# A change to a kernel

A Trainium2 kernel in raw Bass. Each change is traced through the code before it is run; then its result is given, and at the end why.

## The inputs

From the reference program:

~~~python
kernel_name = 'mk_adaln_ffn_d1_seqx_r8_3f3190'
~~~

The reference program's inputs, by name, type and shape:

~~~text
x: float32 [8, 256, 128]
cond_8: float32 [8, 8]
L0_cond_skill_gate: float32 [8, 128, 512]
L0_cond_skill_up: float32 [8, 128, 512]
L0_cond_skill_down: float32 [8, 512, 128]
L0_cond_shared_gate: float32 [128, 512]
L0_cond_shared_up: float32 [128, 512]
L0_cond_shared_down: float32 [512, 128]
L0_ffn_shared_w1: float32 [256, 128]
L0_ffn_shared_w2: float32 [128, 256]
L0_ffn_expert_w1: float32 [8, 256, 128]
L0_ffn_expert_w2: float32 [8, 128, 256]
L0_ffn_router_w: float32 [8, 128]
L0_ffn_ln_gamma: float32 [128]
L0_ffn_ln_beta: float32 [128]
~~~

## The kernel

This version passes the check below. Parts that the changes do not touch are left out, as marked.

~~~python
from contextlib import ExitStack
import concourse.bass as bass
from concourse import mybir
P = 128
ALU = mybir.AluOpType
ACT = mybir.ActivationFunctionType
F32 = mybir.dt.float32
F16 = mybir.dt.float16
U32 = mybir.dt.uint32
AX = mybir.AxisListType.X
WS = 256.0
LN_EPS = 1e-5
MIN_SCALE = 1e-5
def span(start, size):
    return slice(start, start + size) if isinstance(start, int) else bass.ds(start, size)
def moe_adaln_ffn(nc, x, cond, g_w, u_w, d_w, sg_w, su_w, sd_w, fs1, fs2, fe1, fe2, router, gamma, beta, out):
    B, S, D = x.shape
    E, _, I = g_w.shape
    NE, F, _ = fe1.shape
    assert (B, S, D, E, I, NE, F) == (8, 256, P, 8, 512, 8, 256)
    T = B * S
    BT = 2 * S
    NB = T // BT
    NT = BT // P
    NJ = S // P
    W = 3 * I
    SH = E
    NF = NE + 1
    FC = F // P
    TW = 2 * F
    K2 = 2
    CH = FC * NF
    DOWN_LAG = 3
    GROUPS = NB + 1
    Y_LAG = 4
    mask_dram = nc.dram_tensor("mask_scratch", (NB, NE * BT), F16, kind="Internal").ap()
    with ExitStack() as ctx:
        def sb(name, shape, dt=F32):
            return ctx.enter_context(nc.sbuf_tensor(name, shape, dt))
        def sem(name):
            return ctx.enter_context(nc.semaphore(name))
        ident = sb("ident", [P, P])
# ... lines 43 to 59 left out
        raw = region[:, 0:3 * W].rearrange("p (s w) -> p s w", s=3)
        mask_sb = region[:, :].bitcast(F16)
        w16 = sb("w16", [P, (E + 1) * 2 * W], F16)
        f1_raw = sb("f1_raw", [P, NF * F])
        f2_raw = sb("f2_raw", [P, NF * F])
        sum1 = sb("sum1", [P, NF * FC])
        sum2 = sb("sum2", [P, NF])
        sc1 = sb("sc1", [P, NF * FC])
        sc2 = sb("sc2", [P, NF])
        hs1 = sb("hs1", [P, 2, NF * FC])
        hs2 = sb("hs2", [P, 2, NF])
        abs_junk = sb("abs_junk", [P, 2 * TW], F16)
        above = sb("above", [P, TW], F16)
        below = sb("below", [P, TW], F16)
        tern = sb("tern", [P, NF * TW], F16)
        ternT = sb("ternT", [P, NF * TW], F16)
        sc2T = sb("sc2T", [NE, P])
# ... lines 77 to 87 left out
        h16 = sb("h16", [P, 2, T], F16)
# ... lines 89 to 102 left out
        hm = w16_old[:, 0:3, :, BT:2 * BT]
# ... lines 104 to 106 left out
        def bank(name):
            return ctx.enter_context(nc.psum_tensor(name, [P, 512], F32))
# ... lines 109 to 112 left out
        ps_b = bank("ps_b")
# ... lines 114 to 127 left out
        whi_done = sem("whi_done")
        wlo_done = sem("wlo_done")
# ... lines 130 to 133 left out
        gu_done = sem("gu_done")
# ... lines 135 to 148 left out
        hlo_done = sem("hlo_done")
# ... lines 150 to 158 left out
        mask_in = sem("mask_in")
        abs_done = sem("abs_done")
        sc_step = sem("sc_step")
        thr_done = sem("thr_done")
        tstep = sem("tstep")
        tern_done = sem("tern_done")
        ternT_done = sem("ternT_done")
        ternT_copied = sem("ternT_copied")
        hm_done = sem("hm_done")
        z_done = sem("z_done")
# ... lines 169 to 181 left out
        ONE_AHEAD = dict(pe=[logits_done, routeT_done, yT_done], act=[gateT_done, yg_copied],
                         dve=[out_taken, hlo_done, route_done, ysum_done, out_ready])
        block = ctx.enter_context(nc.Block())
        def w_cols(e, part, col):
            return span(e * (2 * W) + (part * W + col), P)
        def w_hi(e, col, size):
            return span(e * (2 * W) + col, size)
        def w_lo(e, col, size):
            return span(e * (2 * W) + (W + col), size)
        def spread(ap, n):
            return ap.unsqueeze(2).broadcast_to([P, ap.shape[1], n])
        def act_hi(c):
            return c % 3 != 2
        def act_hi_count(c):
            return sum(act_hi(m) for m in range(c + 1))
        ACT_HIS, DVE_HIS = act_hi_count(CH - 1), CH - act_hi_count(CH - 1)
# ... lines 198 to 203 left out
            def load_expert(e, slot):
                sp.dma_start(raw[:, slot, 0:I], g_w[e]).then_inc(expert_in[slot], 16)
                sp.dma_start(raw[:, slot, I:2 * I], u_w[e]).then_inc(expert_in[slot], 16)
                sp.dma_start(raw[:, slot, 2 * I:W].rearrange("p (c d) -> p c d", d=D),
                             d_w[e].rearrange("(c p) d -> p c d", p=P)).then_inc(expert_in[slot], 16)
# ... lines 209 to 235 left out
        def _(pe):
            for ahead in ONE_AHEAD["pe"]:
                pe.sem_inc(ahead, 1)
            def gate_up(q, e, batch):
                half, xs = q % 2, span(batch * S, S)
                for bank_, base in ((ps_gate[half], 0), (ps_up[half], I)):
                    for m in range(2):
                        col = base + (2 * half + m) * P
                        dst = bank_[:, m * S:(m + 1) * S]
                        pe.matmul(dst, w16[:, w_cols(e, 0, col)], x16[:, 0, xs], start=True, stop=False)
                        pe.matmul(dst, w16[:, w_cols(e, 0, col)], x16[:, 1, xs], start=False, stop=False)
                        last = pe.matmul(dst, w16[:, w_cols(e, 1, col)], x16[:, 0, xs], start=False, stop=True)
                last.then_inc(gu_done, 1)
# ... lines 249 to 265 left out
            def shared_turn(i, first):
                for q in range(4):
                    if q == 0:
                        pe.wait_ge(xlo_done, i + 1)
                    if first and q == 0:
                        pe.wait_ge(wlo_done, 1)
                    if first and q == 1:
                        pe.wait_ge(rt_copied, 1)
                    if not first or q >= 2:
                        pe.wait_ge(prod_done, i * 4 + (q - 1))
                    gate_up(q, SH, i * 2 + q // 2)
                    d = q - DOWN_LAG
                    if first and d < 0:
                        continue
                    pe.wait_ge(alo_done, i * 4 + (d + 1))
                    if d % 2 == 0:
                        if first:
                            pe.wait_ge(xlo_done, 2)
                        else:
                            pe.wait_ge(out_taken, i * 2 + d // 2)
                    down(d, SH, ps_out[(d % 4) // 2][:, 0:S], d % 2 == 0, d % 2 == 1)
# ... lines 287 to 289 left out
            def tern_transpose(group):
                for k, f in enumerate(group):
                    for m in range(TW // P):
                        last = pe.transpose(ps_b16[:, k * TW + m * P:k * TW + (m + 1) * P],
                                            tern[:, span(f * TW + m * P, P)], ident16[:, :])
                last.then_inc(ternT_done, 1)
            def to_tokens(n):
                pe.wait_ge(out_taken, n * 2 + (B + 3))
                for t in range(NT):
                    last = pe.transpose(ps_a[:, t * P:(t + 1) * P], c_sb[:, t * P:(t + 1) * P], ident[:, :])
                last.then_inc(t1_done, 1)
            def to_features(n):
                pe.wait_ge(norm_done, n + 1)
                for t in range(NT):
                    last = pe.transpose(ps_a[:, t * P:(t + 1) * P], norm[:, t, :], ident[:, :])
                last.then_inc(t2_done, 1)
            def logits(n, groups_copied):
                pe.wait_ge(ternT_copied, groups_copied)
                pe.wait_ge(h_done, n + 1)
                for t in range(NT):
                    last = pe.matmul(ps_b[:, t * NE:(t + 1) * NE], h_sb[:, t * P:(t + 1) * P], routerT[:, :],
                                     start=True, stop=True)
                last.then_inc(logits_done, 1)
            def route_transpose(n):
                pe.wait_ge(route_done, n + 2)
                for t in range(NT):
                    last = pe.transpose(ps_b[:, t * P:(t + 1) * P], route[:, t, :], ident[:, :])
                last.then_inc(routeT_done, 1)
            def chosen_turn(i, first=False, norming=True, routing=True):
                def chosen(turn, unit):
                    at = top_i[0:1, span(turn * 16 + (unit // 2 * 8 + unit % 2), 1)]
                    return pe.value_load(at, min_val=0, max_val=E - 1)
                here = [chosen(i, unit) for unit in range(4)]
                before = [SH, SH] if first else [chosen(i - 1, 2), chosen(i - 1, 3)]
                for q in range(8):
                    pe.wait_ge(prod_done, i * 8 + (2 * B + q - 1))
                    gate_up(q, here[q // 2], i * 2 + q // 4)
                    if q == 0 and norming:
                        if routing:
                            pe.wait_ge(gateT_done, i - 1)
                        pe.wait_ge(tern_done, i)
                        tern_transpose([i * 2 - 2, i * 2 - 1])
                    if q == 1 and routing:
                        to_features(i - 2)
                    if q == 3 and routing:
                        logits(i - 2, i)
                    if q == 5 and norming:
                        to_tokens(i - 1)
                    if q == 6 and routing:
                        route_transpose(i - 2)
                    d = q - DOWN_LAG
                    pe.wait_ge(alo_done, i * 8 + (2 * B + d + 1))
                    if first and d < 0:
                        if d % 2 == 0:
                            pe.wait_ge(out_taken, B + d // 2)
                        down(d, SH, ps_out[(d % 4) // 2][:, 0:S], d % 2 == 0, d % 2 == 1)
                    else:
                        if d % 4 == 0:
                            pe.wait_ge(out_taken, i * 2 + (B + d // 4))
                        e = here[d // 2] if d >= 0 else before[(d % 4) // 2]
                        down(d, e, ps_out[(d % 8) // 4][:, 0:S], d % 4 == 0, d % 4 == 3)
# ... lines 351 to 399 left out
            def ffn_turn(k, first):
                for c in range(CH):
                    f = c // FC
                    if not first or c >= 3:
                        pe.wait_ge(silu_done, k * CH + (c - 2))
                    elif c != 1:
                        pe.wait_ge(prod_done, 4 * B + 2 * B - (c == 0))
                    if first and c % FC == 0:
                        pe.wait_ge(ternT_copied, f // 2 + 1)
                    if c == 0:
                        pe.wait_ge(hlo_done, k + 2)
                    elif c % FC == 0:
                        pe.wait_ge(hm_done, k * NE + f)
                    first_layer(k, c)
                    if first and c < 3:
                        d = c + 5
                        pe.wait_ge(alo_done, 4 * B + 2 * B - 3 + c + 1)
                        down(d, (last_e0 if d == 5 else last_e), ps_out[1][:, 0:S], False, d == 7)
                    if not first and c == 0:
                        pe.wait_ge(out_taken, 2 * B + 1)
                        pe.wait_ge(yg_copied, k)
                        gate_product(k - 1)
                    if not first and c == 8:
                        pe.wait_ge(out_ready, k)
                        y_transpose(k - 1)
                    if first:
                        if c == 0:
                            pe.wait_ge(gateT_done, 3)
                            pe.wait_ge(tern_done, 4)
                            tern_transpose([6, 7])
                        if c == 1:
                            to_features(2)
                        if c == 3:
                            logits(2, 4)
                        if c == 5:
                            to_tokens(3)
                        if c == 7:
                            route_transpose(2)
                        if c == 9:
                            pe.wait_ge(gateT_done, 4)
                            pe.wait_ge(tern_done, 5)
                            pe.wait_ge(thr_done, GROUPS)
                            pe.transpose(ps_b[0:NE, 2 * P:3 * P], sc2[:, 1:NF], ident[:, :])
                            tern_transpose([8])
                        if c == 10:
                            to_features(3)
                        if c == 12:
                            logits(3, 5)
                        if c == 16:
                            route_transpose(3)
                    if not first or c >= Y_LAG:
                        second_layer_turn(k, c, first)
# ... lines 452 to 461 left out
        def _(act):
# ... lines 463 to 476 left out
            for part in range(3):
# ... lines 478 to 480 left out
                if part == 0:
                    for n in range(NB):
                        act.wait_ge(xt_done, n + 1)
                        act.activation(x16[:, 0, n * BT:(n + 1) * BT], x_bank[n][:, :],
                                       ACT.Copy).then_inc(xhi_done, 1)
            act.wait_ge(rt_ready, 1)
            act.activation(routerT[:, :], ps_up[1][:, 0:NE], ACT.Copy).then_inc(rt_copied, 1)
            def gelu(q):
                act.activation(g_sb[:, q % 2, :], ps_gate[q % 2][:, :], ACT.Gelu_apprx_tanh,
                               scale=1.0 / WS).then_inc(gelu_done, 1)
            def act_part_hi(q):
                act.activation(a16[:, q % 4, 0, :], a_sb[:, q % 2, :], ACT.Copy).then_inc(ahi_done, 1)
            def expert_hi(slot, e, loads):
                act.wait_ge(expert_in[slot], loads)
                act.activation(w16[:, w_hi(e, 0, W)], raw[:, slot, :], ACT.Copy, scale=WS).then_inc(whi_done, 1)
            def shared_turn(i, first):
                for q in range(4):
                    act.wait_ge(gu_done, i * 4 + (q + 1))
                    if not first or q >= 2:
                        act.wait_ge(prod_done, i * 4 + (q - 1))
                    gelu(q)
                    if not first or q >= 1:
                        act.wait_ge(prod_done, i * 4 + q)
                        if not first:
                            act.wait_ge(down_done, i * 4 + (q - 3))
                        act_part_hi(q - 1)
                    if q % 2 == 1:
                        expert_hi(q // 2, i * 2 + q // 2, i * 48 + 48)
            shared_turn(0, True)
            with act.Fori(1, B // 2) as i:
                shared_turn(i, False)
            def abs_sums(g, group):
                act.wait_ge(thr_done, g)
                for k, f in enumerate(group):
                    junk = abs_junk[:, k * TW:(k + 1) * TW]
                    for c in range(FC):
                        act.activation(junk[:, c * P:(c + 1) * P], f1_raw[:, span(f * (FC * P) + c * P, P)], ACT.Abs,
                                       accum_out=sum1[:, span(f * FC + c, 1)])
                    last = act.activation(junk[:, F:TW], f2_raw[:, span(f * F, F)], ACT.Abs,
                                          accum_out=sum2[:, span(f, 1)])
                last.then_inc(abs_done, 1)
            def copy_ternT(g, group):
                act.wait_ge(ternT_done, g + 1)
                act.activation(ternT[:, span(group[0] * TW, len(group) * TW)], ps_b16[:, 0:len(group) * TW],
                               ACT.Copy).then_inc(ternT_copied, 1)
            def features(n):
                act.wait_ge(t2_done, n + 1)
                act.wait_ge(logits_done, n + 1)
                act.wait_ge(hlo_done, n + 1)
                act.activation(h_sb[:, :], ps_a[:, :], ACT.Identity, bias=beta_sb[:, :],
                               scale=gamma_sb[:, :]).then_inc(h_done, 1)
                act.wait_ge(h_done, n + 1)
                act.activation(h16[:, 0, span(n * BT, BT)], h_sb[:, :], ACT.Copy).then_inc(hhi_done, 1)
            def half_tanh(n):
                act.wait_ge(ldif_done, n + 1)
                act.wait_ge(route_done, n + 1)
                act.activation(lth[:, :, :], ldif[:, :, :], ACT.Tanh, scale=0.5).then_inc(tanh_done, 1)
            def copy_route(n):
                act.wait_ge(routeT_done, n + 2)
                act.activation(maskT[:, span(n * BT, BT)], ps_b[0:NE, :], ACT.Copy).then_inc(maskT_done, 1)
                act.activation(gateT[:, span(n * BT, BT)], ps_b[32:32 + NE, :], ACT.Copy).then_inc(gateT_done, 1)
            def chosen_turn(i, norming=True, routing=True):
                for q in range(8):
                    act.wait_ge(gu_done, i * 8 + (2 * B + q + 1))
                    act.wait_ge(prod_done, i * 8 + (2 * B + q - 1))
                    gelu(q)
                    act.wait_ge(prod_done, i * 8 + (2 * B + q))
                    act.wait_ge(down_done, i * 8 + (2 * B + q - 4))
                    act_part_hi(q - 1)
                    if q == 1 and norming:
                        copy_ternT(i - 1, [i * 2 - 2, i * 2 - 1])
                    if q == 2 and routing:
                        features(i - 2)
                    if q == 3:
                        abs_sums(i, [i * 2, i * 2 + 1])
                    if q == 4 and routing:
                        half_tanh(i - 2)
                    if q == 7 and routing:
                        copy_route(i - 2)
            act.wait_ge(small_in, 48)
            act.wait_ge(ffn_in, 64)
            chosen_turn(0, norming=False, routing=False)
            chosen_turn(1, routing=False)
            with act.Fori(2, NB) as i:
                chosen_turn(i)
            def chunk_hi(k, c, m, early):
                if act_hi(m % CH):
                    act.wait_ge(silu_done, k * CH + (m + 1))
                    if not early:
                        act.wait_ge(y_done, k * CH + (m - 5))
                    act.activation(s16[:, m % 6, 0, :], s_sb[m % 3], ACT.Copy).then_inc(shi_act, 1)
            def ffn_turn(k, first):
                for c in range(CH):
                    act.wait_ge(z_done, k * CH + (c + 1))
                    if not first or c >= 3:
                        act.wait_ge(slo_done, k * CH + (c - 2))
                    f = c // FC
                    act.activation(s_sb[c % 3], z_bank[c % 3][:, :], ACT.Silu,
                                   scale=sc1[:, f * FC + c % FC:f * FC + c % FC + 1]).then_inc(silu_done, 1)
                    if not first or c >= 1:
                        chunk_hi(k, c, c - 1, first and c < 7)
                    if not first and c == 1:
                        act.wait_ge(yg_done, k)
                        act.wait_ge(ysum_done, k)
                        act.activation(y_gate, ps_out[1][:, :], ACT.Copy).then_inc(yg_copied, 1)
                    if c == 7:
                        act.wait_ge(y_done, k * CH + FC)
                        act.wait_ge(ysum_done, k + 1)
                        act.activation(y_shared, ps_ys[:, :], ACT.Copy,
                                       scale=sc2[:, 0:1]).then_inc(ys_taken, 1)
                    if first:
                        if c == 1:
                            copy_ternT(3, [6, 7])
                        if c == 3:
                            features(2)
                        if c == 5:
                            half_tanh(2)
                        if c == 8:
                            copy_route(2)
                        if c == 10:
                            copy_ternT(4, [8])
                            act.activation(sc2T[:, :], ps_b[0:NE, 2 * P:3 * P], ACT.Copy).then_inc(ternT_copied, 1)
                        if c == 11:
                            features(3)
                        if c == 14:
                            half_tanh(3)
                        if c == 17:
                            copy_route(3)
            act.wait_ge(prod_done, 6 * B)
            act.wait_ge(down_done, 6 * B - 4)
            act_part_hi(7)
            abs_sums(4, [8])
            act.wait_ge(thr_done, 4)
            ffn_turn(0, True)
            with act.Fori(1, NB) as k:
                ffn_turn(k, False)
            chunk_hi(NB, 0, -1, False)
            act.wait_ge(yg_done, NB)
            act.wait_ge(ysum_done, NB)
            act.activation(y_gate, ps_out[1][:, :], ACT.Copy).then_inc(yg_copied, 1)
        @block.vector
        def _(dve):
# ... lines 623 to 638 left out
            def weight_lo(e, slot, col, size):
                return dve.scalar_tensor_tensor(out=w16[:, w_lo(e, col, size)], in0=raw[:, slot, col:col + size],
                                                scalar=WS, in1=w16[:, w_hi(e, col, size)],
                                                op0=ALU.mult, op1=ALU.subtract)
# ... lines 643 to 651 left out
            def product(q, weight):
                dve.scalar_tensor_tensor(out=a_sb[:, q % 2, :], in0=g_sb[:, q % 2, :], scalar=weight,
                                         in1=ps_up[q % 2][:, :], op0=ALU.mult, op1=ALU.mult).then_inc(prod_done, 1)
            def act_part_lo(q):
                dve.tensor_tensor(a16[:, q % 4, 1, :], a_sb[:, q % 2, :], a16[:, q % 4, 0, :],
                                  ALU.subtract).then_inc(alo_done, 1)
            def take_shared(u, half, cols_at):
                dve.wait_ge(down_done, u * 2 + 2)
                dve.tensor_scalar(shared[:, span(cols_at, S)], ps_out[half][:, 0:S], 1.0 / (WS * WS), None,
                                  ALU.mult).then_inc(out_taken, 1)
            def shared_turn(i, first):
                for q in range(4):
                    dve.wait_ge(gelu_done, i * 4 + (q + 1))
                    if not first or q >= 2:
                        dve.wait_ge(alo_done, i * 4 + (q - 1))
                    product(q, 1.0)
                    if q % 2 == 1:
                        if not first:
                            take_shared(i * 2 + (q // 2 - 2), q // 2, i * (2 * S) + (q // 2 - 2) * S)
                        e = i * 2 + q // 2
                        dve.wait_ge(whi_done, e + 4)
                        weight_lo(e, q // 2, 0, W).then_inc(wlo_done, 1)
            shared_turn(0, True)
            with dve.Fori(1, B // 2) as i:
                shared_turn(i, False)
            def take_batch(n, b):
                dve.wait_ge(down_done, n * 8 + (2 * B + 4 * b + 4))
                if b == 0:
                    dve.wait_ge(t1_done, n)
                dve.scalar_tensor_tensor(out=c_sb[:, b * S:(b + 1) * S], in0=ps_out[b][:, 0:S],
                                         scalar=1.0 / (WS * WS), in1=shared[:, span(n * BT + b * S, S)],
                                         op0=ALU.mult, op1=ALU.add).then_inc(out_taken, 1)
            def statistics(n):
                dve.wait_ge(t1_done, n + 1)
                for t in range(NT):
                    last = dve.bn_stats(stats[:, t, :], ps_a[:, t * P:(t + 1) * P])
                last.then_inc(st_step, 1)
                dve.wait_ge(st_step, n * 3 + 1)
                dve.tensor_tensor(msum[:, :], stats[:, :, 1], stats[:, :, 4], ALU.add)
                dve.tensor_tensor(mdif[:, :], stats[:, :, 1], stats[:, :, 4], ALU.subtract)
                dve.tensor_tensor(m2[:, :], stats[:, :, 2], stats[:, :, 5], ALU.add).then_inc(st_step, 1)
                dve.wait_ge(st_step, n * 3 + 2)
                dve.tensor_scalar(mean[:, :], msum[:, :], 0.5, None, ALU.mult)
                dve.scalar_tensor_tensor(out=mdif2[:, :], in0=mdif[:, :], scalar=0.25, in1=mdif[:, :],
                                         op0=ALU.mult, op1=ALU.mult)
                dve.tensor_scalar(m2[:, :], m2[:, :], 1.0 / D, LN_EPS, ALU.mult, ALU.add).then_inc(st_step, 1)
                dve.wait_ge(st_step, n * 3 + 3)
                dve.wait_ge(rstd_done, n)
                dve.tensor_tensor(var_e[:, :], m2[:, :], mdif2[:, :], ALU.add).then_inc(var_done, 1)
            def normalise(n):
                dve.wait_ge(rstd_done, n + 1)
                dve.wait_ge(t2_done, n)
                for t in range(NT):
                    last = dve.tensor_scalar(norm[:, t, :], ps_a[:, t * P:(t + 1) * P], mean[:, t:t + 1],
                                             rstd[:, t:t + 1], ALU.subtract, ALU.mult)
                last.then_inc(norm_done, 1)
            def h_lo(n):
                dve.wait_ge(hhi_done, n + 1)
                dve.tensor_tensor(h16[:, 1, span(n * BT, BT)], h_sb[:, :], h16[:, 0, span(n * BT, BT)],
                                  ALU.subtract).then_inc(hlo_done, 1)
            RS = 9
            def choose(n):
                lg = ps_b[:, 0:NT * NE].rearrange("p (t e) -> p t e", e=NE)
                dve.wait_ge(logits_done, n + 2)
                dve.tensor_reduce(lmax[:, :], lg, AX, ALU.max).then_inc(rstep, 1)
                dve.wait_ge(rstep, n * RS + 1)
                dve.tensor_tensor(ldif[:, :, :], lg, spread(lmax[:, :], NE), ALU.subtract).then_inc(ldif_done, 1)
                dve.wait_ge(ldif_done, n + 1)
                dve.scalar_tensor_tensor(out=score[:, :, :], in0=ldif[:, :, :], scalar=0.0, in1=rank_desc[:, :, :],
                                         op0=ALU.is_ge, op1=ALU.mult).then_inc(rstep, 1)
                dve.wait_ge(rstep, n * RS + 2)
                dve.tensor_reduce(smax[:, :], score[:, :, :], AX, ALU.max).then_inc(rstep, 1)
                dve.wait_ge(rstep, n * RS + 3)
                dve.wait_ge(routeT_done, n + 1)
                dve.tensor_tensor(route[:, :, 0:NE], score[:, :, :], spread(smax[:, :], NE),
                                  ALU.is_equal).then_inc(rstep, 1)
            def gates(n):
# ... lines 729 to 740 left out
                dve.tensor_tensor(route[:, :, 32:32 + NE], route[:, :, 0:NE], spread(prob[:, :], NE),
                                  ALU.mult).then_inc(route_done, 1)
            def thresholds(g, f, size):
                one, two = span(f * FC, size * FC), span(f, size)
                dve.wait_ge(abs_done, g + 1)
                dve.tensor_scalar(sc1[:, one], sum1[:, one], 1.0 / D, MIN_SCALE, ALU.mult, ALU.max)
                dve.tensor_scalar(sc2[:, two], sum2[:, two], 1.0 / F, MIN_SCALE, ALU.mult,
                                  ALU.max).then_inc(sc_step, 1)
                dve.wait_ge(sc_step, g + 1)
                for sign in range(2):
                    dve.tensor_scalar(hs1[:, sign, one], sc1[:, one], 0.5 - sign, None, ALU.mult)
                    last = dve.tensor_scalar(hs2[:, sign, two], sc2[:, two], 0.5 - sign, None, ALU.mult)
                last.then_inc(thr_done, 1)
            def chosen_turn(i, first=False, norming=True, routing=True):
                for q in range(8):
                    dve.wait_ge(gelu_done, i * 8 + (2 * B + q + 1))
                    dve.wait_ge(alo_done, i * 8 + (2 * B + q - 1))
                    product(q, mix_w[:, span(i * 4 + (q // 4 * 2 + q // 2 % 2), 1)])
                    if not first or q >= 1:
                        dve.wait_ge(ahi_done, i * 8 + (2 * B + q))
                        dve.wait_ge(down_done, i * 8 + (2 * B + q - 4))
                        act_part_lo(q - 1)
                    if first and q in (1, 3):
                        take_shared(B - 2 + q // 2, q // 2, (B - 2 + q // 2) * S)
                    if q == 2 and routing:
                        h_lo(i - 2)
                    if q == 3 and norming:
                        take_batch(i - 1, 1)
                    if q == 4:
                        thresholds(i, i * 2, 2)
                        if routing:
                            choose(i - 2)
                    if q == 5 and norming:
                        statistics(i - 1)
                    if q == 5 and routing:
                        gates(i - 2)
                    if q == 7:
                        take_batch(i, 0)
                        if norming:
                            normalise(i - 1)
            dve.wait_ge(pick, 2 * B + 4)
            dve.wait_ge(const_done, 1)
            chosen_turn(0, first=True, norming=False, routing=False)
            chosen_turn(1, routing=False)
            with dve.Fori(2, NB) as i:
                chosen_turn(i)
            def mask_tokens(k, f):
                mask = mask_sb[:, span(k * (NE * BT) + (f - 1) * BT, BT)].unsqueeze(1).broadcast_to([P, 2, BT])
                dve.tensor_tensor(hm[:, f % 3, :, :], h16[:, :, span(k * BT, BT)], mask,
                                  ALU.mult).then_inc(hm_done, 1)
            def chunk_parts(k, m, early):
                his = act_hi_count(m)
                if not early:
                    dve.wait_ge(y_done, k * CH + (m - 5))
                if act_hi(m % CH):
                    dve.wait_ge(shi_act, k * ACT_HIS + his)
                else:
                    dve.wait_ge(silu_done, k * CH + (m + 1))
                    dve.tensor_copy(s16[:, m % 6, 0, :], s_sb[m % 3]).then_inc(shi_dve, 1)
                    dve.wait_ge(shi_dve, k * DVE_HIS + (m + 1 - his))
                dve.tensor_tensor(s16[:, m % 6, 1, :], s_sb[m % 3], s16[:, m % 6, 0, :],
                                  ALU.subtract).then_inc(slo_done, 1)
# ... lines 803 to 810 left out
            def finish(n):
                dve.wait_ge(yT_done, n + 2)
                dve.wait_ge(out_stored, n * 16 + 16)
                dve.tensor_tensor(out_sb, ps_a[:, :], x_tok[:, span(n * BT, BT)],
                                  ALU.add).then_inc(out_ready, 1)
            def ffn_turn(k, first):
                dve.wait_ge(mask_in, k * 16 + 16)
                for c in range(CH):
                    f = c + 1 if c < 2 else c // 2 + 2
                    if f <= NE and (c < 2 or c % 2 == 0):
                        if f > 3:
                            dve.wait_ge(z_done, k * CH + (f - 2) * FC)
                        elif not first:
                            dve.wait_ge(z_done, k * CH)
                        mask_tokens(k, f)
                    if first and c == 0:
                        dve.wait_ge(ahi_done, 6 * B)
                        dve.wait_ge(down_done, 6 * B - 4)
                        act_part_lo(7)
                    if not first or c >= 1:
                        chunk_parts(k, c - 1, first and c < 7)
                    if not first and c == 4:
                        add_y(k - 1)
                    if not first and c == 10:
                        finish(k - 1)
                    if first:
                        if c == 1:
                            thresholds(4, 8, 1)
                        if c == 3:
                            h_lo(2)
                            take_batch(3, 1)
                        if c == 4:
                            choose(2)
                        if c == 6:
                            gates(2)
                            statistics(3)
                        if c == 8:
                            normalise(3)
                        if c == 11:
                            h_lo(3)
                        if c == 13:
                            choose(3)
                        if c == 15:
                            gates(3)
# ... lines 855 to 861 left out
        def _(pool):
# ... lines 863 to 872 left out
            def shared_turn(i, first):
                for q in range(4):
                    pool.wait_ge(ahi_done, i * 4 + (q + 1))
                    if not first:
                        pool.wait_ge(down_done, i * 4 + (q - 3))
                    pool.tensor_tensor(a16[:, q, 1, :], a_sb[:, q % 2, :], a16[:, q, 0, :],
                                       ALU.subtract).then_inc(alo_done, 1)
            shared_turn(0, True)
            with pool.Fori(1, B // 2) as i:
                shared_turn(i, False)
            def round_weights(g, f, last_of_group):
                pool.wait_ge(thr_done, g + 1)
                for sign, (dst, op) in enumerate(((above, ALU.is_gt), (below, ALU.is_lt))):
                    for c in range(FC):
                        n = f * FC + c
                        pool.tensor_scalar(dst[:, c * P:(c + 1) * P], f1_raw[:, n * P:(n + 1) * P],
                                           hs1[:, sign, n:n + 1], None, op)
                    last = pool.tensor_scalar(dst[:, F:TW], f2_raw[:, f * F:(f + 1) * F], hs2[:, sign, f:f + 1],
                                              None, op)
                last.then_inc(tstep, 1)
                pool.wait_ge(tstep, 2 * f + 1)
                done = pool.tensor_tensor(tern[:, f * TW:(f + 1) * TW], above[:, :], below[:, :], ALU.subtract)
                done.then_inc(tstep, 1)
                pool.wait_ge(tstep, 2 * f + 2)
                if last_of_group:
                    pool.sem_inc(tern_done, 1)
            def inverse_deviation(n):
                pool.wait_ge(const_step, 3)
                pool.wait_ge(var_done, n + 1)
                pool.wait_ge(norm_done, n)
                pool.tensor_tensor(rstd[:, :], var_e[:, :], neg_half[:, :], ALU.pow).then_inc(rstd_done, 1)
            for g in range(NB):
                round_weights(g, 2 * g, False)
                if g >= 1:
                    inverse_deviation(g - 1)
                round_weights(g, 2 * g + 1, True)
            round_weights(NB, 2 * NB, True)
            inverse_deviation(NB - 1)
_INS = ["x", "cond_8", "L0_cond_skill_gate", "L0_cond_skill_up", "L0_cond_skill_down", "L0_cond_shared_gate",
        "L0_cond_shared_up", "L0_cond_shared_down", "L0_ffn_shared_w1", "L0_ffn_shared_w2", "L0_ffn_expert_w1",
        "L0_ffn_expert_w2", "L0_ffn_router_w", "L0_ffn_ln_gamma", "L0_ffn_ln_beta"]
def kernel(**inputs):
# ... lines 915 to 919 left out
    for name in _INS:
        a = np.ascontiguousarray(inputs[name])
        arrays[f"in_{name}"] = a
        args.append(nc.dram_tensor(f"in_{name}", a.shape, mybir.dt.from_np(a.dtype), kind="ExternalInput").ap())
    out = nc.dram_tensor("out", arrays["in_x"].shape, F32, kind="ExternalOutput").ap()
# ... lines 925 to 928 left out
~~~

## The check

Each version is built for the chip and then run in the instruction-level simulator with its race detector on. The run must end, and the outputs must be finite and agree with the reference within bounds. A version can fail by a data race, a semaphore race, a deadlock, NaN or inf, wrong values, a read of memory that it has not written, or a refusal by the build. The simulator fills memory that was never written with NaN and refuses most reads of bytes that still belong to an earlier tile.

## Change 1, to the kernel above

~~~diff
--- before.py
+++ after.py
@@ -191,7 +191,7 @@
         def spread(ap, n):
             return ap.unsqueeze(2).broadcast_to([P, ap.shape[1], n])
         def act_hi(c):
-            return c % 3 != 2
+            return c % 2 == 0
         def act_hi_count(c):
             return sum(act_hi(m) for m in range(c + 1))
         ACT_HIS, DVE_HIS = act_hi_count(CH - 1), CH - act_hi_count(CH - 1)
@@ -319,20 +319,25 @@
                 def chosen(turn, unit):
                     at = top_i[0:1, span(turn * 16 + (unit // 2 * 8 + unit % 2), 1)]
                     return pe.value_load(at, min_val=0, max_val=E - 1)
-                here = [chosen(i, unit) for unit in range(4)]
-                before = [SH, SH] if first else [chosen(i - 1, 2), chosen(i - 1, 3)]
+                here, before = [chosen(i, 0)], [SH, SH]
                 for q in range(8):
                     pe.wait_ge(prod_done, i * 8 + (2 * B + q - 1))
                     gate_up(q, here[q // 2], i * 2 + q // 4)
-                    if q == 0 and norming:
+                    if q < 2 and not first:
+                        before[q] = chosen(i - 1, 2 + q)
+                    if q % 2 == 1 and q < 7:
+                        here.append(chosen(i, q // 2 + 1))
+                    if q == (6 if first else 1):
                         if routing:
                             pe.wait_ge(gateT_done, i - 1)
-                        pe.wait_ge(tern_done, i)
-                        tern_transpose([i * 2 - 2, i * 2 - 1])
+                        if not first:
+                            pe.wait_ge(ternT_copied, i)
+                        pe.wait_ge(tern_done, i + 1)
+                        tern_transpose([0] if first else [i * 2 - 1, i * 2])
                     if q == 1 and routing:
                         to_features(i - 2)
                     if q == 3 and routing:
-                        logits(i - 2, i)
+                        logits(i - 2, i + 1)
                     if q == 5 and norming:
                         to_tokens(i - 1)
                     if q == 6 and routing:
@@ -405,7 +410,7 @@
                     elif c != 1:
                         pe.wait_ge(prod_done, 4 * B + 2 * B - (c == 0))
                     if first and c % FC == 0:
-                        pe.wait_ge(ternT_copied, f // 2 + 1)
+                        pe.wait_ge(ternT_copied, (f + 1) // 2 + 1)
                     if c == 0:
                         pe.wait_ge(hlo_done, k + 2)
                     elif c % FC == 0:
@@ -425,26 +430,24 @@
                     if first:
                         if c == 0:
                             pe.wait_ge(gateT_done, 3)
-                            pe.wait_ge(tern_done, 4)
-                            tern_transpose([6, 7])
+                            pe.wait_ge(tern_done, GROUPS)
+                            tern_transpose([7, 8])
                         if c == 1:
                             to_features(2)
                         if c == 3:
-                            logits(2, 4)
+                            logits(2, GROUPS)
                         if c == 5:
                             to_tokens(3)
                         if c == 7:
                             route_transpose(2)
                         if c == 9:
                             pe.wait_ge(gateT_done, 4)
-                            pe.wait_ge(tern_done, 5)
                             pe.wait_ge(thr_done, GROUPS)
-                            pe.transpose(ps_b[0:NE, 2 * P:3 * P], sc2[:, 1:NF], ident[:, :])
-                            tern_transpose([8])
+                            pe.transpose(ps_b[0:NE, 0:P], sc2[:, 1:NF], ident[:, :]).then_inc(ternT_done, 1)
                         if c == 10:
                             to_features(3)
                         if c == 12:
-                            logits(3, 5)
+                            logits(3, GROUPS + 1)
                         if c == 16:
                             route_transpose(3)
                     if not first or c >= Y_LAG:
@@ -490,35 +493,34 @@
                                scale=1.0 / WS).then_inc(gelu_done, 1)
             def act_part_hi(q):
                 act.activation(a16[:, q % 4, 0, :], a_sb[:, q % 2, :], ACT.Copy).then_inc(ahi_done, 1)
-            def expert_hi(slot, e, loads):
+            def expert_hi(slot, e, part, loads):
                 act.wait_ge(expert_in[slot], loads)
-                act.activation(w16[:, w_hi(e, 0, W)], raw[:, slot, :], ACT.Copy, scale=WS).then_inc(whi_done, 1)
+                act.activation(w16[:, w_hi(e, part * I, I)], raw[:, slot, part * I:(part + 1) * I], ACT.Copy,
+                               scale=WS).then_inc(whi_done, 1)
             def shared_turn(i, first):
                 for q in range(4):
                     act.wait_ge(gu_done, i * 4 + (q + 1))
                     if not first or q >= 2:
                         act.wait_ge(prod_done, i * 4 + (q - 1))
                     gelu(q)
+                    expert_hi(q // 2, i * 2 + q // 2, q % 2, i * 48 + 48)
                     if not first or q >= 1:
                         act.wait_ge(prod_done, i * 4 + q)
                         if not first:
                             act.wait_ge(down_done, i * 4 + (q - 3))
                         act_part_hi(q - 1)
                     if q % 2 == 1:
-                        expert_hi(q // 2, i * 2 + q // 2, i * 48 + 48)
+                        expert_hi(q // 2, i * 2 + q // 2, 2, i * 48 + 48)
             shared_turn(0, True)
             with act.Fori(1, B // 2) as i:
                 shared_turn(i, False)
-            def abs_sums(g, group):
-                act.wait_ge(thr_done, g)
-                for k, f in enumerate(group):
-                    junk = abs_junk[:, k * TW:(k + 1) * TW]
-                    for c in range(FC):
-                        act.activation(junk[:, c * P:(c + 1) * P], f1_raw[:, span(f * (FC * P) + c * P, P)], ACT.Abs,
-                                       accum_out=sum1[:, span(f * FC + c, 1)])
-                    last = act.activation(junk[:, F:TW], f2_raw[:, span(f * F, F)], ACT.Abs,
-                                          accum_out=sum2[:, span(f, 1)])
-                last.then_inc(abs_done, 1)
+            def abs_sums(f, k):
+                junk = abs_junk[:, k * TW:(k + 1) * TW]
+                for c in range(FC):
+                    act.activation(junk[:, c * P:(c + 1) * P], f1_raw[:, span(f * (FC * P) + c * P, P)], ACT.Abs,
+                                   accum_out=sum1[:, span(f * FC + c, 1)])
+                act.activation(junk[:, F:TW], f2_raw[:, span(f * F, F)], ACT.Abs,
+                               accum_out=sum2[:, span(f, 1)]).then_inc(abs_done, 1)
             def copy_ternT(g, group):
                 act.wait_ge(ternT_done, g + 1)
                 act.activation(ternT[:, span(group[0] * TW, len(group) * TW)], ps_b16[:, 0:len(group) * TW],
@@ -539,7 +541,7 @@
                 act.wait_ge(routeT_done, n + 2)
                 act.activation(maskT[:, span(n * BT, BT)], ps_b[0:NE, :], ACT.Copy).then_inc(maskT_done, 1)
                 act.activation(gateT[:, span(n * BT, BT)], ps_b[32:32 + NE, :], ACT.Copy).then_inc(gateT_done, 1)
-            def chosen_turn(i, norming=True, routing=True):
+            def chosen_turn(i, first=False, routing=True):
                 for q in range(8):
                     act.wait_ge(gu_done, i * 8 + (2 * B + q + 1))
                     act.wait_ge(prod_done, i * 8 + (2 * B + q - 1))
@@ -547,19 +549,23 @@
                     act.wait_ge(prod_done, i * 8 + (2 * B + q))
                     act.wait_ge(down_done, i * 8 + (2 * B + q - 4))
                     act_part_hi(q - 1)
-                    if q == 1 and norming:
-                        copy_ternT(i - 1, [i * 2 - 2, i * 2 - 1])
+                    if q == 0:
+                        act.wait_ge(thr_done, i + 1)
+                        abs_sums(i * 2 + 1, 0)
+                    if q == 1:
+                        abs_sums(i * 2 + 2, 1)
+                    if q == (7 if first else 2):
+                        copy_ternT(i, [0] if first else [i * 2 - 1, i * 2])
                     if q == 2 and routing:
                         features(i - 2)
-                    if q == 3:
-                        abs_sums(i, [i * 2, i * 2 + 1])
                     if q == 4 and routing:
                         half_tanh(i - 2)
                     if q == 7 and routing:
                         copy_route(i - 2)
             act.wait_ge(small_in, 48)
             act.wait_ge(ffn_in, 64)
-            chosen_turn(0, norming=False, routing=False)
+            abs_sums(0, 0)
+            chosen_turn(0, first=True, routing=False)
             chosen_turn(1, routing=False)
             with act.Fori(2, NB) as i:
                 chosen_turn(i)
@@ -590,7 +596,7 @@
                                        scale=sc2[:, 0:1]).then_inc(ys_taken, 1)
                     if first:
                         if c == 1:
-                            copy_ternT(3, [6, 7])
+                            copy_ternT(4, [7, 8])
                         if c == 3:
                             features(2)
                         if c == 5:
@@ -598,8 +604,8 @@
                         if c == 8:
                             copy_route(2)
                         if c == 10:
-                            copy_ternT(4, [8])
-                            act.activation(sc2T[:, :], ps_b[0:NE, 2 * P:3 * P], ACT.Copy).then_inc(ternT_copied, 1)
+                            act.wait_ge(ternT_done, GROUPS + 1)
+                            act.activation(sc2T[:, :], ps_b[0:NE, 0:P], ACT.Copy).then_inc(ternT_copied, 1)
                         if c == 11:
                             features(3)
                         if c == 14:
@@ -609,8 +615,7 @@
             act.wait_ge(prod_done, 6 * B)
             act.wait_ge(down_done, 6 * B - 4)
             act_part_hi(7)
-            abs_sums(4, [8])
-            act.wait_ge(thr_done, 4)
+            act.wait_ge(thr_done, GROUPS)
             ffn_turn(0, True)
             with act.Fori(1, NB) as k:
                 ffn_turn(k, False)
@@ -665,12 +670,14 @@
                     if not first or q >= 2:
                         dve.wait_ge(alo_done, i * 4 + (q - 1))
                     product(q, 1.0)
+                    e = i * 2 + q // 2
+                    dve.wait_ge(whi_done, e * 3 + (q % 2 + 4))
+                    weight_lo(e, q // 2, q % 2 * I, I)
                     if q % 2 == 1:
                         if not first:
                             take_shared(i * 2 + (q // 2 - 2), q // 2, i * (2 * S) + (q // 2 - 2) * S)
-                        e = i * 2 + q // 2
-                        dve.wait_ge(whi_done, e + 4)
-                        weight_lo(e, q // 2, 0, W).then_inc(wlo_done, 1)
+                        dve.wait_ge(whi_done, e * 3 + 6)
+                        weight_lo(e, q // 2, 2 * I, I).then_inc(wlo_done, 1)
             shared_turn(0, True)
             with dve.Fori(1, B // 2) as i:
                 shared_turn(i, False)
@@ -742,7 +749,7 @@
                                   ALU.mult).then_inc(route_done, 1)
             def thresholds(g, f, size):
                 one, two = span(f * FC, size * FC), span(f, size)
-                dve.wait_ge(abs_done, g + 1)
+                dve.wait_ge(abs_done, g * 2 + 1)
                 dve.tensor_scalar(sc1[:, one], sum1[:, one], 1.0 / D, MIN_SCALE, ALU.mult, ALU.max)
                 dve.tensor_scalar(sc2[:, two], sum2[:, two], 1.0 / F, MIN_SCALE, ALU.mult,
                                   ALU.max).then_inc(sc_step, 1)
@@ -766,10 +773,10 @@
                         h_lo(i - 2)
                     if q == 3 and norming:
                         take_batch(i - 1, 1)
-                    if q == 4:
-                        thresholds(i, i * 2, 2)
-                        if routing:
-                            choose(i - 2)
+                    if q == 2:
+                        thresholds(i + 1, i * 2 + 1, 2)
+                    if q == 4 and routing:
+                        choose(i - 2)
                     if q == 5 and norming:
                         statistics(i - 1)
                     if q == 5 and routing:
@@ -780,14 +787,11 @@
                             normalise(i - 1)
             dve.wait_ge(pick, 2 * B + 4)
             dve.wait_ge(const_done, 1)
+            thresholds(0, 0, 1)
             chosen_turn(0, first=True, norming=False, routing=False)
             chosen_turn(1, routing=False)
             with dve.Fori(2, NB) as i:
                 chosen_turn(i)
-            def mask_tokens(k, f):
-                mask = mask_sb[:, span(k * (NE * BT) + (f - 1) * BT, BT)].unsqueeze(1).broadcast_to([P, 2, BT])
-                dve.tensor_tensor(hm[:, f % 3, :, :], h16[:, :, span(k * BT, BT)], mask,
-                                  ALU.mult).then_inc(hm_done, 1)
             def chunk_parts(k, m, early):
                 his = act_hi_count(m)
                 if not early:
@@ -814,15 +818,7 @@
                 dve.tensor_tensor(out_sb, ps_a[:, :], x_tok[:, span(n * BT, BT)],
                                   ALU.add).then_inc(out_ready, 1)
             def ffn_turn(k, first):
-                dve.wait_ge(mask_in, k * 16 + 16)
                 for c in range(CH):
-                    f = c + 1 if c < 2 else c // 2 + 2
-                    if f <= NE and (c < 2 or c % 2 == 0):
-                        if f > 3:
-                            dve.wait_ge(z_done, k * CH + (f - 2) * FC)
-                        elif not first:
-                            dve.wait_ge(z_done, k * CH)
-                        mask_tokens(k, f)
                     if first and c == 0:
                         dve.wait_ge(ahi_done, 6 * B)
                         dve.wait_ge(down_done, 6 * B - 4)
@@ -834,8 +830,6 @@
                     if not first and c == 10:
                         finish(k - 1)
                     if first:
-                        if c == 1:
-                            thresholds(4, 8, 1)
                         if c == 3:
                             h_lo(2)
                             take_batch(3, 1)
@@ -880,34 +874,52 @@
             shared_turn(0, True)
             with pool.Fori(1, B // 2) as i:
                 shared_turn(i, False)
-            def round_weights(g, f, last_of_group):
-                pool.wait_ge(thr_done, g + 1)
-                for sign, (dst, op) in enumerate(((above, ALU.is_gt), (below, ALU.is_lt))):
-                    for c in range(FC):
-                        n = f * FC + c
-                        pool.tensor_scalar(dst[:, c * P:(c + 1) * P], f1_raw[:, n * P:(n + 1) * P],
-                                           hs1[:, sign, n:n + 1], None, op)
-                    last = pool.tensor_scalar(dst[:, F:TW], f2_raw[:, f * F:(f + 1) * F], hs2[:, sign, f:f + 1],
-                                              None, op)
+            def compare(f, sign):
+                if sign == 0:
+                    pool.wait_ge(thr_done, (f + 1) // 2 + 1)
+                dst, op = ((above, ALU.is_gt), (below, ALU.is_lt))[sign]
+                for c in range(FC):
+                    n = f * FC + c
+                    pool.tensor_scalar(dst[:, c * P:(c + 1) * P], f1_raw[:, n * P:(n + 1) * P],
+                                       hs1[:, sign, n:n + 1], None, op)
+                last = pool.tensor_scalar(dst[:, F:TW], f2_raw[:, f * F:(f + 1) * F], hs2[:, sign, f:f + 1], None, op)
                 last.then_inc(tstep, 1)
-                pool.wait_ge(tstep, 2 * f + 1)
-                done = pool.tensor_tensor(tern[:, f * TW:(f + 1) * TW], above[:, :], below[:, :], ALU.subtract)
-                done.then_inc(tstep, 1)
-                pool.wait_ge(tstep, 2 * f + 2)
-                if last_of_group:
+            def combine(f):
+                pool.wait_ge(tstep, 3 * f + 2)
+                pool.tensor_tensor(tern[:, f * TW:(f + 1) * TW], above[:, :], below[:, :],
+                                   ALU.subtract).then_inc(tstep, 1)
+                pool.wait_ge(tstep, 3 * f + 3)
+                if f % 2 == 0:
                     pool.sem_inc(tern_done, 1)
             def inverse_deviation(n):
                 pool.wait_ge(const_step, 3)
                 pool.wait_ge(var_done, n + 1)
                 pool.wait_ge(norm_done, n)
                 pool.tensor_tensor(rstd[:, :], var_e[:, :], neg_half[:, :], ALU.pow).then_inc(rstd_done, 1)
-            for g in range(NB):
-                round_weights(g, 2 * g, False)
-                if g >= 1:
-                    inverse_deviation(g - 1)
-                round_weights(g, 2 * g + 1, True)
-            round_weights(NB, 2 * NB, True)
-            inverse_deviation(NB - 1)
+            for f in range(NF):
+                compare(f, 0)
+                if f % 2 == 0 and f >= 4:
+                    inverse_deviation(f // 2 - 2)
+                compare(f, 1)
+                combine(f)
+            def mask_tokens(k, f):
+                mask = mask_sb[:, span(k * (NE * BT) + (f - 1) * BT, BT)].unsqueeze(1).broadcast_to([P, 2, BT])
+                pool.tensor_tensor(hm[:, f % 3, :, :], h16[:, :, span(k * BT, BT)], mask,
+                                   ALU.mult).then_inc(hm_done, 1)
+            def mask_turn(k, first):
+                pool.wait_ge(mask_in, k * 16 + 16)
+                pool.wait_ge(hlo_done, k + 2)
+                for f in range(1, NF):
+                    if f > 3:
+                        pool.wait_ge(z_done, k * CH + (f - 2) * FC)
+                    elif not first:
+                        pool.wait_ge(z_done, k * CH)
+                    mask_tokens(k, f)
+                    if first and f == 4:
+                        inverse_deviation(NB - 1)
+            mask_turn(0, True)
+            with pool.Fori(1, NB) as k:
+                mask_turn(k, False)
 _INS = ["x", "cond_8", "L0_cond_skill_gate", "L0_cond_skill_up", "L0_cond_skill_down", "L0_cond_shared_gate",
         "L0_cond_shared_up", "L0_cond_shared_down", "L0_ffn_shared_w1", "L0_ffn_shared_w2", "L0_ffn_expert_w1",
         "L0_ffn_expert_w2", "L0_ffn_router_w", "L0_ffn_ln_gamma", "L0_ffn_ln_beta"]
~~~

### Trace

Constants: NB=4, FC=2, NF=9, CH=18, GROUPS=5, B=8, E=8.

1. Hunks in order.
- `act_hi`: even chunks; ACT_HIS=DVE_HIS=9; `s16`, `shi_act`, `shi_dve`.
- PE `chosen_turn`: `value_load`s move into the q loop; transposes into `ps_b16` regrouped [0],[1,2],[3,4],[5,6]; waits on `ternT_copied`, `tern_done`, `logits` shift.
- PE `ffn_turn`: `ternT_copied` wait; group [7,8]; `sc2` transpose to `ps_b[0:NE, 0:P]`, incrementing `ternT_done`.
- ACT `expert_hi`: three parts per expert; `whi_done`, `raw`, `w16`.
- ACT `abs_sums`: one f per call; `abs_junk`, `abs_done`, `thr_done`.
- ACT `chosen_turn`/`ffn_turn`: calls moved; `sc2T` copy.
- DVE `weight_lo` in three parts; `thresholds` moved; `mask_tokens` removed.
- Pool: `compare`/`combine` on `above`, `below`, `tstep`; `inverse_deviation` moved; `mask_turn` added on `hm`.

2. `act_hi`. `chunk_parts(k, -1)`: `act_hi_count(-1)`=0, m%CH=17. Before, 17%3=2 gave DVE; now 17 is odd, DVE again. The wait `shi_dve >= k*9 + 0` matches nine DVE copies per turn (m=-1,1,...,15; turn 0 supplies 8, then m=-1 of turn 1 is the ninth). For m=1: his=1, wait 9k+1. ACT increments at m=0,2..16: m=16 waits 9k+9. The counts agree.

3. `whi_done`. The prologue gives 3 (old wait e+4 for e=0). New order per expert e: part q%2=0, part 1, part 2 give 3e+4, 3e+5, 3e+6. DVE waits `e*3+(q%2+4)` and `e*3+6`: matching. ACT waits `expert_in[slot] >= i*48+48`, all three DMAs. The refill of `raw` is left out; `wlo_done` still increments once per expert, on the part 2 instruction. Parts 0 and 1 read `raw` earlier on the same DVE queue, which the Trainium skill (PSUM page) describes as strict FIFO; these are reads, not a same-engine read-after-write. Deadlock? ACT at q=0 of turn i needs the load of expert 2i, which can depend only on expert 2i-2's low part, done in turn i-1 at q=1. No cycle. The two low parts of turn i lie in `w16` columns of e≠SH, which PE's shared turn does not read.

4. PE indices. `here[q//2]` at q=2 needs entry 1, appended at q=1; entries 2, 3 at q=3, 5. `down` at q=0: d=-3, `before[(1)//2]`=before[0], set at q=0 earlier in the body; q=1: d=-2, before[1], set at q=1; q=2 before[1]. d=4 uses here[2]. All defined in time.

5. `abs_done`/`thr_done`. ACT: f0 gives 1; turn i gives 2i+2, 2i+3. `thresholds(g)` waits 2g+1: g=0→1, g=i+1→2i+3; g=4→9, f=7,8. `thr_done` reaches 5. Write after write on `abs_junk` slot 0: `abs_sums(2i+1,0)` waits `thr_done >= i+1`, which followed `abs_done >= 2i+1`, covering all earlier junk writes; slot 1 at q=1 comes after the same wait. Closed by that wait. DVE's new `thresholds(0,0,1)` depends on ACT `abs_sums(0,0)` only.

6. Pool `tstep`. Per f: compare0 3f+1, compare1 3f+2, combine 3f+3. `above` for f+1 is rewritten after the wait `tstep >= 3f+3`. `thr_done` waits: f=0→1, f=1,2→2, f=7,8→5, matching the groups. `tern_done` rises after f=0,2,4,6,8: PE waits i+1, then 5. Cover is exact.

7. Sharing of `ps_b` (alias `ps_b16` defined in left-out lines). `ternT_done`: 1 at turn 0, i+1 at turn i, 5 at c=0, 6 at c=9. Turn 1 q=1 waits `ternT_copied>=1`; turn i waits i, and `gateT_done >= i-1`... for i=2 that is 1. Old code used the same value, and `gateT_done` is not in the printed ONE_AHEAD: it is (`act=[gateT_done, ...]`), so 1 is the pre-increment and i=3 waits copy_route(0). DVE `choose(0)` reads were ordered before `route_transpose(0)` via `route_done`. `logits(i-2, i+1)` waits the copy at ACT q=2, before `features`. At ffn c=0, `gateT_done>=3` follows copy_route(1), later on ACT than copy_ternT(3). c=9: the `sc2` transpose waits `gateT_done>=4` (copy_route(2) reads done); ACT waits `ternT_done>=6`; `logits(3, 6)` waits for the sc2T copy. `first_layer` waits: f=0→1, f=6→4, f=7,8→5 at c=14, given at ACT c=1. Closed.

8. Deadlock in chosen turns. Turn 0: PE q=6 needs `tern_done` 1, from thr 1 only. Turn 1: PE q=1 needs f=1,2 rounded; thresholds(1) came at DVE turn 0 q=2. Turn 2: needs f=4 combined; Pool runs `inverse_deviation(0)` inside f=4: `var_done>=1` from DVE turn 1 q=5; thr 3 from turn 1 q=2. `normalise(0)` at turn 1 q=7 needs `rstd_done` 1: available, since f=3 needs only thr 3. f=6: inv(1), var 2 at turn 2 q=5, norm 1. f=8: inv(2), turn 3 q=5; PE needs `tern_done` 5 at ffn c=0. DVE q=2 thresholds needs ACT q=1, which needs `prod_done` of q=0 only. No cycle.

9. `mask_turn(0)`. Pool waits `mask_in>=16` and `hlo_done>=2` (h_lo(0), pre-increment counted). `mask_in` was waited at the head of DVE's turn 0, so block 0's mask is independent of later DVE work. f=1..3 free; f=4 waits `z_done>=4` (first_layer c=3). PE c=2 waits `hm_done` 1, c=4→2, c=6→3. Then inv(3): var 4 from `statistics(3)` at DVE c=6, needing `to_tokens(3)` at PE c=5. PE c=10 needs hm 5: Pool f=5 comes after inv(3) and z≥6. DVE c=6 needs chunk_parts(5), silu 6, PE c≤5, and `gates(2)` from `logits(2)` at c=3. `norm_done>=3` came in turn 3. `to_features(3)` at c=10 needs normalise(3) at DVE c=8: silu 8, plus `y_done>=2` for m=7, from second-layer work at c≥4 (left out). No cycle is visible.

10. `hm` reuse. Slot f%3; f>3 waits z ≥ (f-2)*2, the end of expert f-3's chunks 2(f-3), 2(f-3)+1. For k≥1, f=1..3 wait k*18. Does the first write in turn 0 race older readers of `w16_old`? DVE's old write came after its chosen turns; Pool now writes after f=8 work, `mask_in` and `hlo_done`. Pool's inv(2) followed `var_done` 3 (DVE turn 3 q=5), weaker than end of turn 3. `hm` overlays `w16_old[:, 0:3, :, BT:2*BT]`, columns 512..1024 if rows are experts: up weights of experts 0..2, read by `gate_up` in turn 3 up to q=7. What orders Pool after that read? `mask_in>=16` needs maskT of block 0, ready in turn 2, and the definition and DMA timing are left out. inv(2) orders after DVE q=5 of turn 3, hence `gelu_done` for q=5, hence gate_up q≤5. After it: compare(8,1), combine(8), then the mask write with no wait on `gu_done` or `prod_done`. gate_up q=6,7 with a chosen expert in 0..2 can still read `w16`. The old DVE position followed product(7), ordering after gate_up 7. That order is removed. If `w16_old` views the hi/lo up columns, Pool writes unordered with PE reads whose expert is register-chosen; the race occurs when here[3] is among the overlaid experts, or always if the detector is conservative.

11. Weighing. Counts and cycles close. The open item is step 10: the Pool write to `hm`, an alias named after `w16`, lost the ordering behind turn 3's last `gate_up`. Unless the left-out mask load waits for that point, a data race on SBUF is expected first; a pass remains possible.

Verdict before the run: it fails with a data race (chance of passing: 45 in 100).

### Result

The version failed with a data race.

~~~text
RaceCondition: Single-core race (core 0)
WRITE(w16) without proper synchronization with prior op READ(w16) which is PE instruction #895, but this WRITE is only synchronized with PE instructions through #881.
Prior Instruction I-2688 :  PE Matmult out=[dt.float32@ps_up0_set:[[512, 128], [1, 256]]] in=[dt.float16@x16_set:R[PE_tmp_2444][[4096, 128], [1, 256]], dt.float16@w16_set:R[PE_tmp_2685][[27648, 128], [1, 128]]] start_tensor_calc=False stop_tensor_calc=False tile_size=(128, 128) tile_position=(0, 0) 
Current Instruction I-5250 :  PL TensorTensor wait:S[hlo_done]>=2 out=[dt.float16@w16_set+3584:[[27648, 128], [1536, 2], [1, 512]]] in=[dt.float16@h16_set:[[4096, 128], [2048, 2], [1, 512]], dt.float16@region_set:[[16384, 128], [0, 2], [1, 512]]] op=AluOpType.mult  update:S[hm_done]++1
~~~

## Trying a fix

Step 10 found it: Pool's `hm` write for f=1, at `w16` offset 3584, is ordered only through PE #881, while PE #895, an up matmul into `ps_up0`, still reads `w16`. Pool must wait for turn 3's last `gate_up`, which raises `gu_done` to 48, or `6 * B`.

~~~diff
--- before.py
+++ after.py
@@ -918,4 +918,5 @@
                     if first and f == 4:
                         inverse_deviation(NB - 1)
+            pool.wait_ge(gu_done, 6 * B)
             mask_turn(0, True)
             with pool.Fori(1, NB) as k:
~~~

The count is 16 from the shared turns plus 32 from the chosen turns, raised by each last up matmul, so 48 covers every weight read under `hm`. No cycle appears: `rstd_done` 3, `tern_done` 5 and every earlier Pool step precede the wait, and PE needs none of the masks before it. The main risk is a hidden race in the left-out aliases or SP loads, now that DVE no longer waits on `mask_in`. Chance of passing: 82 in 100.

The patched version passed the check.

The patched version passed the check, which bears out the missing order; it was not run on a chip. The wait cures the fault and keeps the masks on Pool. It gives up any overlap of the first masks with turn 3's last `gate_up`. A wait for `prod_done` at `6 * B` in the same place, which was not run, would also cover the reads, since `product(7)` comes after ACT's wait for `gu_done` at 48. The remark on left-out aliases and SP loads was a guess.

## Why change 1 failed

The rule, from the message and the Trainium skill ("Trainium Architecture — The Big Picture"): engines synchronise only through semaphores. Before the change DVE wrote `hm` after `product(7)`, behind `gelu_done >= 48` and ACT's `gu_done >= 48`. After it Pool's first `hm` write had no wait that reaches past PE #881. By "TensorE: Matmul & The Clock Gate", matmuls end in program order, so the last one's increment covers the rest. On a chip (not run) Pool could overwrite up weights still being read.

The trace in hindsight. Step 10 decided it, by the right cause.

One false phrase, step 7: "`gateT_done` is not in the printed ONE_AHEAD"; it is listed under `act`, as the same sentence then corrects.

The message settles the doubts of steps 10 and 11: `w16_old` does view the hi and lo up columns, and the mask load does not order Pool after turn 3's last `gate_up`.

Steps resting on left-out lines or a guess: 3 (refill of `raw`), 7 (`ps_b16`), 9 (`y_done`), 10 (`w16_old`, `mask_in`). The trace named no second fault; the patched version passes with those places unchanged.

To carry over. When an instruction moves to another engine in raw Bass, find the last readers and writers of the bytes it writes, under every alias, and the last writers of the bytes it reads. Check that the new engine is ordered after them, by a wait of its own or through a chain of waits, since the old engine's earlier waits do not move along.
